# A change to a kernel

A Trainium2 kernel in raw Bass. Each change is traced through the code before it is run; then its result is given, and at the end why.

## The inputs

The reference program's inputs, by name, type and shape:

~~~text
L0_attn_x: float32 [2, 2048, 256]
L0_attn_Wq1: float32 [256, 256]
L0_attn_Wq2: float32 [256, 256]
L0_attn_Wk1: float32 [256, 256]
L0_attn_Wk2: float32 [256, 256]
L0_attn_Wv: float32 [256, 512]
L0_attn_Wo: float32 [512, 256]
L0_attn_lq1: float32 [16, 16]
L0_attn_lk1: float32 [16, 16]
L0_attn_lq2: float32 [16, 16]
L0_attn_lk2: float32 [16, 16]
L0_ffn_w1_w: float32 [1024, 256]
L0_ffn_w1_s: float32 [1024]
L0_ffn_w2_w: float32 [1024, 256]
L0_ffn_w2_s: float32 [1024]
L0_ffn_h1_w: float32 [1024, 1024]
L0_ffn_h1_s: float32 [1024]
L0_ffn_h2_w: float32 [1024, 1024]
L0_ffn_h2_s: float32 [1024]
L0_ffn_w3_w: float32 [256, 1024]
L0_ffn_w3_s: float32 [256]
~~~

## The kernel

This version passes the check below. Parts that the changes do not touch are left out, as marked.

~~~python
import math
from contextlib import ExitStack
import concourse.bass as bass
from concourse import mybir
F32 = mybir.dt.float32
F32R = mybir.dt.float32r
BF16 = mybir.dt.bfloat16
I32 = mybir.dt.int32
ACT = mybir.ActivationFunctionType
ALU = mybir.AluOpType
AXIS = mybir.AxisListType
BATCH, SEQ, EMBED = 2, 2048, 256
HEADS, HEAD_DIM = 16, 16
VALUE_DIM = 2 * HEAD_DIM
HIDDEN = 1024
TOKENS = BATCH * SEQ
PARTS = 128
TILE = 512
SUBS = TILE // PARTS
TILES = TOKENS // TILE
BLOCKS = TOKENS // PARTS
EC = EMBED // PARTS
HC = HIDDEN // PARTS
VC = HEADS * VALUE_DIM // PARTS
KEY_BLOCKS = SEQ // PARTS
QUERY_TILES = SEQ // TILE
# ... lines 27 to 31 left out
SCORE_ROWS = 3 * HEAD_DIM
SHIFT_ROWS = 2
STACK_ROWS = SCORE_ROWS + SHIFT_ROWS
HALF_ROWS = 64
ONES_ROW = 32
KINDS = ("q1", "q2", "k1", "k2")
# ... lines 38 to 43 stand in the diff
def ffn_views(whole):
# ... lines 45 to 51 stand in the diff
    ones = nc.dram_tensor("ones", (HALF_ROWS - SCORE_ROWS, TOKENS), F32, kind="Internal").ap()
    diffs = nc.dram_tensor("diffs", (BLOCKS, PARTS, HEADS, VALUE_DIM), F32, kind="Internal").ap()
    with ExitStack() as ctx:
# ... lines 55 to 67 stand in the diff
        attn_sems, attn_credits = attention_sems(finish)
        with ExitStack() as weights:
            whole = weights.enter_context(nc.sbuf_tensor("ffn_r", [PARTS, CHUNKS, CHUNK], F32R))
# ... lines 71 to 81 stand in the diff
        finish_phase(nc, keep, sems, "full", False, ffn_views(whole_w), x, wo, diffs, out)
class Room:
# ... lines 84 to 89 left out
    def sb(self, name, shape, dt=F32):
        return self.ctx.enter_context(self.nc.sbuf_tensor(f"{self.phase}_{name}", shape, dt))
    def twins(self, name, shape):
        with self.nc.sbuf_tensor(f"{self.phase}_{name}_raw", shape, F32) as raw:
            pass
        return raw, self.sb(name, shape, F32R)
    def ps(self, name, shape):
        return self.ctx.enter_context(self.nc.psum_tensor(f"{self.phase}_{name}", shape, F32))
    def sem(self, name):
        return self.ctx.enter_context(self.nc.semaphore(f"{self.phase}_{name}"))
    def block(self):
        return self.ctx.enter_context(self.nc.Block())
def give_credits(eng, credits):
# ... lines 103 to 113 stand in the diff
    with Room(nc, "proj") as room:
        wqk_raw, wqk_low = room.twins("wqk_low", [PARTS, len(KINDS), EC, EMBED])
        wqk = [room.sb("wqk_high", [PARTS, len(KINDS), EC, EMBED], F32R), wqk_low]
# ... lines 117 to 123 stand in the diff
        xt_twins = [room.twins(f"xt{u}_low", [PARTS, EC, TILE]) for u in range(2)]
        xt_raw = [raw for raw, _ in xt_twins]
# ... lines 126 to 136 stand in the diff
        wqk_loaded = [room.sem(f"wqk_loaded{n}") for n in range(len(KINDS))]
        wv_loaded = room.sem("wv_loaded")
        lam_loaded = room.sem("lam_loaded")
        scales_loaded = room.sem("scales_loaded")
        x_loaded = [room.sem(f"x_loaded{u}") for u in range(2)]
        w_loaded = [room.sem(f"w_loaded{n}") for n in range(STAGES)]
# ... lines 143 to 159 left out
        w_rounded = room.sem("w_rounded")
        compared = room.sem("compared")
# ... lines 162 to 164 left out
        copy_stored = [room.sem(f"copy_stored{n}") for n in range(COPIES)]
# ... lines 166 to 169 left out
        cut_high = room.sem("cut_high")
        cut_done = room.sem("cut_done")
        big_ready = room.sem("big_ready")
        big_reduced = room.sem("big_reduced")
        flag_steps = room.sem("flag_steps")
        def value_tile(t, m):
            s = m - (M_TILES - SUBS) if t == 0 else m
            return s if 0 <= s < SUBS else None
# ... lines 178 to 188 stand in the diff
            def load_x(t):
                sp.dma_start(xt_raw[t % 2][:, :, :].rearrange("p c n -> p (c n)"), xt_in[t]).then_inc(x_loaded[t % 2], 16)
            def load_w(k):
                sp.dma_start(stage[k % STAGES][:, :], ffn[k]).then_inc(w_loaded[k % STAGES], 16)
            load_x(0)
# ... lines 194 to 199 stand in the diff
                             v_sb[a][:, 0:HEADS // 2, :, :].rearrange("p h s d -> p (h s d)")).then_inc(preset_stored, 16)
            for t in range(TILES):
                for m in range(M_TILES):
                    n = M_TILES * t + m
                    kind, c = divmod(m, EC)
                    if m == 1 and 1 <= t < LAST:
                        sp.wait_ge(qk_projected, M_TILES * t)
# ... lines 207 to 209 left out
                    sp.dma_start(qk_raw[kind // 2, c * PARTS:(c + 1) * PARTS, kind % 2, bass.ts(t, TILE)], copies[n % COPIES][:, :]).then_inc(copy_stored[n % COPIES], 16)
                    if c == 0:
                        if n == 0:
                            sp.wait_ge(rows_set, 4)
                            sp.dma_start(ones, k0[SCORE_ROWS:HALF_ROWS, :]).then_inc(ones_stored, 16)
                        stack, places = ((q0, QUERY_PLACES), (k0, KEY_PLACES))[kind // 2]
# ... lines 216 to 234 stand in the diff
                pool.memset(v_sb[a][:, 0:HEADS // 2, :, :], value).then_inc(preset_set, 1)
            pool.memset(ident[:, :], 0.0).then_inc(ident_done, 1)
            pool.wait_ge(ident_done, 1)
            pool.affine_select(out=ident[:, :], in_=ident[:, :], compare_op=ALU.not_equal, fill=1.0, base=0,
                               pattern=[[-1, PARTS]], channel_multiplier=1).then_inc(ident_done, 1)
            pool.wait_ge(ident_done, 2)
            for i, (stack, value) in enumerate(((q0, 0.0), (k0, 1.0))):
                for s in range(2):
                    if i + s > 0:
                        pool.wait_ge(rows_set, 2 * i + s)
                    pool.memset(stack[s * HALF_ROWS + ONES_ROW:(s + 1) * HALF_ROWS, :], value).then_inc(rows_set, 1)
# ... lines 246 to 248 left out
                pool.memset(v_sb[u][:, :, :, VALUE_DIM - 1:VALUE_DIM], 1.0).then_inc(ones_done, 1)
            give_credits(pool, later_credits)
# ... lines 251 to 269 stand in the diff
            high_x(0)
            for n in range(len(KINDS)):
                act.wait_ge(wqk_loaded[n], 16)
                nc.scalar.copy(wqk[0][:, n, :, :], wqk_raw[:, n, :, :]).then_inc(wqk_high_done, 1)
            act.wait_ge(wv_centred, 2)
            nc.scalar.copy(wv[0][:, :, :], wv_raw[:, :, :]).then_inc(wv_high_done, 1)
            for t in range(TILES):
                for m in range(M_TILES):
# ... lines 278 to 282 left out
                    nc.scalar.copy(copies[n % COPIES][:, :], qk_ps[n % BANKS][:, :]).then_inc(qk_copied, 1)
                    s = value_tile(t, m)
                    if s is not None:
                        if s == 0:
                            act.wait_ge(ones_done, 2)
                            if t >= 2:
                                act.wait_ge(v_stored[t % 2], 16 * (t // 2))
# ... lines 290 to 305 stand in the diff
                dve.wait_ge(xt_high, t + 1)
                nc.vector.tensor_tensor(xt[t % 2][1][:, :, :], xt_raw[t % 2][:, :, :], xt[t % 2][0][:, :, :].bitcast(F32), ALU.subtract).then_inc(xt_ready, 1)
            def low_w(n):
                dve.wait_ge(wqk_high_done, n + 1)
                nc.vector.tensor_tensor(wqk[1][:, n, :, :], wqk_raw[:, n, :, :], wqk[0][:, n, :, :].bitcast(F32), ALU.subtract).then_inc(wqk_ready, 1)
# ... lines 311 to 317 stand in the diff
                    nc.vector.tensor_tensor(lam_sb[:, 2 * n, :], lam_sb[:, 2 * n, :], lam_sb[:, 2 * n + 1, :], ALU.mult).then_inc(lam_ready, 1)
                dve.wait_ge(lam_ready, 2)
                for n in range(2):
                    nc.vector.tensor_reduce(lam_sum[:, n, :], lam_sb[:, 2 * n, :].rearrange("p (h d) -> p h d", h=HEADS), AXIS.X, ALU.add).then_inc(lam_ready, 1)
            def mark_rows():
                dve.wait_ge(ident_done, 2)
                by_half = ident[:, :].rearrange("p (s r) -> p s r", s=2)
                for which, places in enumerate((QUERY_PLACES, KEY_PLACES)):
                    row = places.index(1) * HEAD_DIM
# ... lines 327 to 329 left out
                nc.vector.scalar_tensor_tensor(keep["low_rows"][:, :], row_sums[:, :, 0], -1.0, row_sums[:, :, 1], ALU.mult, ALU.subtract).then_inc(row_vec, 1)
# ... lines 331 to 336 left out
            nc.vector.scalar_tensor_tensor(wv_raw[:, :, :], wv_mean[:, :].unsqueeze(2).to_broadcast([PARTS, EC * HEADS, VALUE_DIM]),
                                           -1.0 / VALUE_DIM, wv_raw[:, :, :], ALU.mult, ALU.add).then_inc(wv_centred, 1)
            dve.wait_ge(wv_high_done, 1)
            nc.vector.tensor_tensor(wv[1][:, :, :], wv_raw[:, :, :], wv[0][:, :, :].bitcast(F32), ALU.subtract).then_inc(wv_ready, 1)
            for t in range(TILES):
                for m in range(M_TILES):
                    n = M_TILES * t + m
                    which = m // EC // 2
# ... lines 345 to 352 stand in the diff
                        mark_rows()
                    if t == 1 and m == 0:
                        dve.wait_ge(exp_done, 1)
                        nc.vector.scalar_tensor_tensor(keep["neg_lam"][:, :], lam_exp[:, 1, :], -LAM_INIT, lam_exp[:, 0, :], ALU.add, ALU.subtract)
                        dve.wait_ge(row_vec, 4)
                    if m in CUT_AT and t > 0:
                        name = CUT_AT[m]
                        first = 0 if name == "q" else 2 * EC
                        for kind in range(2):
# ... lines 362 to 385 stand in the diff
            for t in range(TILES):
                pe.wait_ge(xt_ready, t + 1)
                for m in range(M_TILES):
                    n = M_TILES * t + m
                    kind, o = divmod(m, EC)
# ... lines 391 to 394 left out
                    for c in range(EC):
                        for i, (a, b) in enumerate(PASSES):
                            last = nc.tensor.matmul(qk_ps[n % BANKS][:, :], wqk[a][:, kind, c, o * PARTS:(o + 1) * PARTS], xt[t % 2][b][:, c, :],
# ... lines 398 to 400 left out
                    if s is not None:
# ... lines 402 to 405 left out
                        for c in range(EC):
                            for i, (a, b) in enumerate(PASSES):
                                last = nc.tensor.matmul(v_ps[s][:, :, :], xt[t % 2][b][:, c, s * PARTS:(s + 1) * PARTS], wv[a][:, c * HEADS:(c + 1) * HEADS, :],
                                                        start=(c == 0 and i == 0), stop=(c == EC - 1 and i == len(PASSES) - 1))
                        last.then_inc(v_projected, 1)
def cut_piece(nc, dve, raw, stack, high, low_rows, made_high, i, made):
    nc.vector.tensor_copy(high, raw).then_inc(made_high, 1)
    dve.wait_ge(made_high, i + 1)
    nc.vector.scalar_tensor_tensor(stack, high.bitcast(F32), low_rows, raw, ALU.mult, ALU.add).then_inc(made, 1)
# ... lines 415 to 435 stand in the diff
def more_head_buffers(room, heads):
    u = len(heads["v"])
    for name in ("q", "k"):
        raw, stack = room.twins(f"{name}{u}", [PARTS, TOKENS])
        heads[f"{name}_raw"].append(raw)
        heads[name].append(stack)
    heads["v"].append(room.sb(f"v{u}", [PARTS, BLOCKS, VALUE_DIM]))
def load_shift(dma, q, shift, sem, h, cols):
    for s in range(2):
        row = s * HALF_ROWS + SCORE_ROWS
        dma(q[row:row + SHIFT_ROWS, cols], shift[:, h, s, cols]).then_inc(sem, 16)
MAX_CHUNKS = [(qb, s, c) for qb in range(KEY_BLOCKS) for s in range(2) for c in range(qb // SUBS + 1)]
MAX_BANKS = 4
MAX_CUTS = 3
MAX_STORES = 2 * 16
def maximum_sems(room):
    sems = {name: room.sem(f"max_{name}") for name in
# ... lines 453 to 455 left out
def maximum_phase(nc, keep, sems, heads, qk_raw, shift, ones):
    CHUNKS = MAX_CHUNKS
    NCH = len(CHUNKS)
    BANKS = MAX_BANKS
    CUTS = MAX_CUTS
# ... lines 461 to 463 left out
    raws = (heads["q_raw"][1], heads["k_raw"][1])
    const_done, loaded, halved, scored, bank_free, reduced, row_ready, transposed, cut, stored, first_loaded = (
        sems[name] for name in ("const_done", "loaded", "halved", "scored", "bank_free", "reduced", "row_ready", "transposed", "cut", "stored", "first_loaded"))
    with Room(nc, "max") as room:
# ... lines 468 to 477 left out
        def _(pool):
            exact = pool.value_load(keep["exact"][0:1, 0:1])
            with pool.If(exact != 0):
# ... lines 481 to 485 left out
                pool.affine_select(out=ident_b[:, :], in_=ident_b[:, :], compare_op=ALU.not_equal, fill=1.0, base=0,
                                   pattern=[[-1, PARTS]], channel_multiplier=1).then_inc(const_done, 1)
        @block.sync
        def _(sp):
            exact = sp.value_load(keep["exact"][0:1, 0:1])
# ... lines 491 to 497 stand in the diff
                        for s in range(2):
                            sp.dma_start(shift[:, h, s, b * SEQ:(b + 1) * SEQ].rearrange("a (r n) -> r a n", n=PARTS),
                                         neg_parts[s * KEY_BLOCKS:(s + 1) * KEY_BLOCKS, :, :].bitcast(F32)).then_inc(stored, 16)
                sp.wait_ge(stored, STORES + STORES * HEADS * BATCH)
                load_shift(sp.dma_start, heads["q"][0][:, :].bitcast(F32), shift, first_loaded, 0, slice(0, TOKENS - TILE))
# ... lines 503 to 505 left out
        def _(pe):
            exact = pe.value_load(keep["exact"][0:1, 0:1])
            with pe.If(exact != 0):
                pe.wait_ge(const_done, 4)
                with pe.Fori(0, HEADS) as h:
                    pe.wait_ge(halved, HALVINGS * h + HALVINGS)
                    for b in range(BATCH):
                        n = h * BATCH + b
                        for m, (qb, s, c) in enumerate(CHUNKS):
                            cols = min(TILE, (qb + 1) * PARTS - c * TILE)
# ... lines 516 to 519 left out
                            last = nc.tensor.matmul(bank[:, 0:cols], q_sb[rows, b * SEQ + qb * PARTS:b * SEQ + (qb + 1) * PARTS],
                                                    k_sb[rows, b * SEQ + c * TILE:b * SEQ + c * TILE + cols], start=True, stop=not on_diagonal)
                            if on_diagonal:
                                last = nc.tensor.matmul(bank[:, cols - PARTS:cols], ident_b[:, :], future[:, :], start=False, stop=True)
# ... lines 524 to 528 left out
        def _(dve):
            exact = dve.value_load(keep["exact"][0:1, 0:1])
            with dve.If(exact != 0):
                nc.vector.memset(chunk_max[:, :, :, :], LOWEST).then_inc(reduced, 1)
                dve.wait_ge(reduced, 1)
                with dve.Fori(0, HEADS) as h:
                    dve.wait_ge(loaded, 16 * STACK_DMAS * h + 16 * STACK_DMAS)
                    for i in range(2 * PIECES):
# ... lines 537 to 543 stand in the diff
                        dve.wait_ge(halved, HALVINGS * h + 2 * i + 2)
                    for b in range(BATCH):
                        n = h * BATCH + b
                        for m, (qb, s, c) in enumerate(CHUNKS):
                            cols = min(TILE, (qb + 1) * PARTS - c * TILE)
# ... lines 549 to 555 left out
                        nc.vector.tensor_scalar(neg[:, :], t_ps[:, :], -1.0, None, ALU.mult).then_inc(cut, 1)
                        dve.wait_ge(cut, CUTS * n + CUTS + 1)
                        nc.vector.tensor_copy(neg_parts[:, 0, :], neg[:, :]).then_inc(cut, 1)
                        dve.wait_ge(cut, CUTS * n + CUTS + 2)
                        nc.vector.tensor_tensor(neg_parts[:, 1, :], neg[:, :], neg_parts[:, 0, :].bitcast(F32), ALU.subtract).then_inc(cut, 1)
PROBS = 4
# ... lines 562 to 573 stand in the diff
        order = list(range(SUBS * t)) + [SUBS * t, SUBS * t + 3]
# ... lines 575 to 577 left out
    END = [max(k for k, (t, _) in enumerate(STEPS) if t == tile) for tile in range(QUERY_TILES)]
# ... lines 579 to 588 left out
    SLOTS = 3
    D = VALUE_DIM
    VEC = 5
    LAST = HEADS - 1
    def window(t, j):
        return max(0, j - SUBS * t) * PARTS
# ... lines 595 to 600 stand in the diff
        recip = room.sb("recip", [PARTS, SUBS * BATCH, 2])
        total = room.sb("total", [PARTS, SUBS * BATCH])
        diff = room.sb("diff", [PARTS, KEY_BLOCKS * BATCH, D])
# ... lines 604 to 618 stand in the diff
                head(h, h % 2, h // 2, h == 0, h == LAST)
        @block.sync
        def _(sp):
# ... lines 622 to 630 stand in the diff
                                 diff[:, :, :].rearrange("p (k b) n -> p k b n", b=BATCH)[:, :, b, :]).then_inc(stored, 16)
            all_heads(head)
            sp.wait_ge(stored, STORES + STORES * HEADS)
        @block.gpsimd
        def _(pool):
            for h in range(HEADS):
                for k, (t, j) in enumerate(STEPS):
# ... lines 638 to 641 left out
                    pool.sem_inc(mask_begun, 1)
# ... lines 643 to 648 stand in the diff
                for n, (k, batches) in enumerate(UNITS):
                    t, j = STEPS[k]
                    off = window(t, j)
                    width = TILE - off
# ... lines 653 to 659 left out
        def _(pe):
# ... lines 661 to 711 left out
            def head(h, u, r, first, last):
# ... lines 713 to 723 left out
        def _(dve):
            def add_shift(t):
                for s in range(2):
                    rows = slice(s * HALF_ROWS + ONES_ROW, (s + 1) * HALF_ROWS)
                    both = q_sb[0][rows, :].rearrange("p (b n) -> p b n", b=BATCH)[:, :, bass.ts(t, TILE)]
                    nc.vector.tensor_scalar(both, both.bitcast(F32), keep["shift_add"][rows, 0:1], None, ALU.add).then_inc(shift_added, 1)
            def finish_query_rows():
                nc.vector.scalar_tensor_tensor(keep["query_rows"][:, :], keep["safe_row"][:, :], -1.0, keep["shift_add"][:, :], ALU.mult, ALU.add).then_inc(shift_ready, 1)
# ... lines 732 to 744 stand in the diff
                dve.wait_ge(probs_free, PROBS + NS * h + END[t] + 1)
# ... lines 746 to 759 left out
                nc.vector.scalar_tensor_tensor(rows[:, :, 0:D - 1], raw[:, :, 1, 0:D - 1], keep["neg_lam"][:, bass.ts(h, 1)], raw[:, :, 0, 0:D - 1], ALU.mult, ALU.add).then_inc(vec, 1)
                dve.wait_ge(vec, v0 + 3)
                nc.vector.tensor_reduce(total[:, :], rows[:, :, 0:D - 1], AXIS.X, ALU.add).then_inc(vec, 1)
                dve.wait_ge(vec, v0 + 4)
                nc.vector.tensor_scalar(rows[:, :, D - 1], total[:, :], -1.0, None, ALU.mult).then_inc(vec, 1)
                dve.wait_ge(vec, v0 + 5)
# ... lines 766 to 772 stand in the diff
            finish_query_rows()
            for h in range(HEADS):
# ... lines 775 to 785 stand in the diff
        block = room.block()
        @block.sync
        def _(sp):
            wide = sp.value_load(keep["wide"][0:1, 0:1])
# ... lines 790 to 814 left out
    ) for which in ("mid", "y")}
# ... lines 816 to 834 left out
def finish_phase(nc, keep, sems, phase, split, weights, x, wo, diffs, out):
# ... lines 836 to 838 left out
    D = VALUE_DIM
    HALF = SUBS // 2
    CUTS = 2 if split else 1
    part_type = F32R if split else F32
    PASSES = [(0, 0), (1, 0), (0, 1)] if split else [(0, 0)]
    with Room(nc, phase) as room:
        wo_p = [room.sb(f"wo{k}", [PARTS, VC, EMBED], part_type) for k in range(CUTS)]
        heads_sb = room.sb("heads", [PARTS, SUBS, HEADS * D])
# ... lines 847 to 853 left out
        xt = [room.sb(f"xt{k}", [PARTS, EC, TILE], part_type) for k in range(CUTS)]
        gate = [room.sb(f"gate{n}", [PARTS, TILE]) for n in range(2)]
        whole = [room.sb(f"whole{n}", [PARTS, TILE]) for n in range(2 * CUTS - 2)]
# ... lines 857 to 863 left out
        ) for which in ("mid", "y")}
# ... lines 865 to 874 left out
        LAST = TILES - 1
# ... lines 876 to 1079 left out
        def _(dve):
# ... lines 1081 to 1165 left out
            def tile(t, u, r, prior, more):
# ... lines 1167 to 1176 left out
                        nc.vector.scalar_tensor_tensor(product, hid_ps[2 * (m % 2) + 1][:, :], keep["s2"][:, m:m + 1], gate[m % 2][:, :],
                                                       ALU.mult, ALU.mult).then_inc(gated, 1)
# ... lines 1179 to 1206 left out
                for s in range(SUBS):
                    dve.wait_ge(y_projected, SUBS * t + s + 1)
                    nc.vector.tensor_tensor(y[:, s, :], y_ps[s % 2][:, s // 2, :], keep["s3"][:, :], ALU.mult).then_inc(y_free, 1)
                    dve.wait_ge(y_free, SUBS * t + 2 * SUBS + s + 1)
                    nc.vector.tensor_tensor(y[:, s, :], y[:, s, :], mid[u][:, s, :], ALU.add).then_inc(y_added, 1)
            def end():
                y_stats(LAST)
# ... lines 1214 to 1220 stand in the diff
    from concourse.bass_utils import run_bass_kernel_spmd
    def rows_first(a):
        return a.reshape(-1, PARTS, a.shape[1]).transpose(1, 0, 2)
# ... lines 1224 to 1227 left out
    laid = {
        "x": x,
        "xt": x.reshape(TILES, TILE, EC, PARTS).transpose(0, 3, 2, 1).reshape(TILES, PARTS, EC * TILE),
        "wqk": np.stack([rows_first(np.asarray(inputs[f"L0_attn_W{kind}"])).reshape(PARTS, EC * EMBED) for kind in KINDS]),
        "wv": rows_first(np.asarray(inputs["L0_attn_Wv"])).reshape(PARTS, EC * HEADS * VALUE_DIM),
# ... lines 1233 to 1239 stand in the diff
    for name, a in laid.items():
        a = np.ascontiguousarray(a)
# ... lines 1242 to 1247 left out
~~~

## The check

Each version is built for the chip and then run in the instruction-level simulator with its race detector on. The run must end, and the outputs must be finite and agree with the reference within bounds. A version can fail by a data race, a semaphore race, a deadlock, NaN or inf, wrong values, a read of memory that it has not written, or a refusal by the build. The simulator fills memory that was never written with NaN and refuses most reads of bytes that still belong to an earlier tile. The race detector takes semaphore waits and drains, with what follows from them, as order. Queue order serves between TensorE's matmuls and transposes, except in the row-tile case below; on another engine it does not order a compute instruction's write after an earlier compute instruction's read, whatever the distance. It also counts as data races, when nothing orders them, two engines on one PSUM bank and 32-partition quadrant, reads included; two matmuls from different row tiles of one tiling mode into one bank and quadrant; and two Pool instructions in which different Q7 cores both read or both write the same 16 partitions, the cores being counted from each operand's start partition. A wait on an engine's compute instruction covers its earlier compute instructions. Most reads of SBUF or PSUM bytes last written under another tensor's name are refused, padding included.

## Change 1, to the kernel above

~~~diff
--- before.py
+++ after.py
@@ -38,6 +38,7 @@
 CHUNK = HIDDEN
 FFN_CHUNKS = {"w1t": (0, 2), "w2t": (2, 4), "h1t": (4, 12), "h2t": (12, 20), "w3t": (20, 22)}
 CHUNKS = 22
+EARLY_CHUNKS = 7
 LAYERS = 2 * HC
 SAFE_BOUND = 30.0
 BOUND_MARGIN = 1.02
@@ -45,7 +46,7 @@
     views = {name: whole[:, a:b, :] for name, (a, b) in FFN_CHUNKS.items()}
     views["w3t"] = views["w3t"].rearrange("p a (c e) -> p (a c) e", e=EMBED)
     return views
-def layer_kernel(nc, x, xt, wqk, wv, wo, lq1, lk1, lq2, lk2, ffn, s1, s2, hs1, hs2, s3, out):
+def layer_kernel(nc, x, xt, wqk, wv, wo, lq1, lk1, lq2, lk2, ffn, scales, s3, out):
     qk_raw = nc.dram_tensor("qk_raw", (2, EMBED, 2, TOKENS), F32, kind="Internal").ap()
     values = nc.dram_tensor("values", (HEADS, PARTS, BLOCKS, VALUE_DIM), F32, kind="Internal").ap()
     shift = nc.dram_tensor("shift", (SHIFT_ROWS, HEADS, 2, TOKENS), F32, kind="Internal").ap()
@@ -55,13 +56,15 @@
         def sb(name, shape, dt=F32):
             return ctx.enter_context(nc.sbuf_tensor(name, shape, dt))
         keep = dict(
-            s1=sb("s1", [PARTS, HC]), s2=sb("s2", [PARTS, HC]), hs1=sb("hs1", [PARTS, HC]), hs2=sb("hs2", [PARTS, HC]),
+            scales=sb("scales", [PARTS, 4, HC]), counts=sb("counts", [PARTS, 2 * CHUNKS]), wide_col=sb("wide_col", [PARTS, 2]),
             s3=sb("s3", [PARTS, EMBED]),
             ident=sb("ident", [PARTS, PARTS]), neg_lam=sb("neg_lam", [PARTS, HEADS]),
             bound=sb("bound", [PARTS, 2]), exact=sb("exact", [PARTS, 1], I32), wide=sb("wide", [PARTS, 1], I32),
             low_rows=sb("low_rows", [PARTS, 2]), shift_row=sb("shift_row", [PARTS, 1]), safe_row=sb("safe_row", [PARTS, 1]),
             shift_add=sb("shift_add", [PARTS, 1]), query_rows=sb("query_rows", [PARTS, 1]),
         )
+        for n, name in enumerate(("s1", "s2", "hs1", "hs2")):
+            keep[name] = keep["scales"][:, n, :]
         finish = ctx.enter_context(Room(nc, "finish"))
         sems, finish_credits = finish_sems(finish)
         max_sems, max_credits = maximum_sems(finish)
@@ -71,11 +74,11 @@
             rounded = ffn_views(whole)
             with Room(nc, "heads") as room:
                 heads = first_head_buffers(room)
-                project_phase(nc, keep, whole, heads, xt, wqk, wv, (lq1, lk1, lq2, lk2), ffn, (s1, s2, hs1, hs2, s3),
+                project_phase(nc, keep, whole, heads, xt, wqk, wv, (lq1, lk1, lq2, lk2), ffn, (scales, s3),
                               qk_raw, values, shift, ones, finish_credits + max_credits + attn_credits)
                 more_head_buffers(room, heads)
                 maximum_phase(nc, keep, max_sems, heads, qk_raw, shift, ones)
-                attention_phase(nc, keep, attn_sems, heads, qk_raw, shift, ones, values, diffs)
+                attention_phase(nc, keep, attn_sems, heads, qk_raw, shift, ones, values, ffn, whole, diffs)
             finish_phase(nc, keep, sems, "split", True, rounded, x, wo, diffs, out)
         whole_w = sb("ffn_f", [PARTS, CHUNKS, CHUNK])
         load_weights_phase(nc, keep, ffn, whole_w)
@@ -103,11 +106,11 @@
     for sem, n in credits:
         eng.sem_inc(sem, n)
 def project_phase(nc, keep, rounded, heads, xt_in, wqk_in, wv_in, lam_in, ffn, ffn_s, qk_raw, values, shift, ones, later_credits):
-    s1, s2, hs1, hs2, s3 = ffn_s
+    scales, s3 = ffn_s
     M_TILES = len(KINDS) * EC
     BANKS = 4
-    COPIES = 4
-    STAGES = 3
+    COPIES = 6
+    STAGES = 2
     PASSES = [(0, 0), (1, 0), (0, 1)]
     LAST = TILES - 1
     q0, k0, v0, spare = heads["q_raw"][0], heads["k_raw"][0], heads["v"][0], heads["spare"]
@@ -117,7 +120,7 @@
         wv_raw, wv_low = room.twins("wv_low", [PARTS, EC * HEADS, VALUE_DIM])
         wv = [room.sb("wv_high", [PARTS, EC * HEADS, VALUE_DIM], F32R), wv_low]
         wv_mean = room.sb("wv_mean", [PARTS, EC * HEADS])
-        lam_sb = spare[:, :].bitcast(F32).rearrange("p (n c) -> p n c", n=4)
+        lam_sb = spare[:, :, :].bitcast(F32).rearrange("p n (m c) -> p (n m) c", m=2)
         lam_sum = room.sb("lam_sum", [PARTS, 2, HEADS])
         lam_exp = room.sb("lam_exp", [PARTS, 2, HEADS])
         row_sums = room.sb("row_sums", [PARTS, 2, 2])
@@ -126,11 +129,10 @@
         xt = [[room.sb(f"xt{u}_high", [PARTS, EC, TILE], F32R), low] for u, (_, low) in enumerate(xt_twins)]
         copies = [room.sb(f"copies{n}", [PARTS, TILE]) for n in range(COPIES)]
         biggest = room.sb("biggest", [PARTS, 2, M_TILES // 2, TILES])
-        big_col = room.sb("big_col", [PARTS, 3])
-        big_all = room.sb("big_all", [PARTS, 3])
+        big_col = room.sb("big_col", [PARTS, 2])
+        big_all = room.sb("big_all", [PARTS, 2])
         v_sb = [room.sb(f"v{u}", [PARTS, HEADS, SUBS, VALUE_DIM]) for u in range(2)]
         stage = [room.sb(f"stage{n}", [PARTS, CHUNK]) for n in range(STAGES)]
-        counts = room.sb("counts", [PARTS, CHUNKS])
         ident = keep["ident"]
         qk_ps = [room.ps(f"qk_ps{n}", [PARTS, TILE]) for n in range(BANKS)]
         v_ps = [room.ps(f"v_ps{s}", [PARTS, HEADS, VALUE_DIM]) for s in range(SUBS)]
@@ -178,11 +180,9 @@
         def copy_free(n):
             m = n % COPIES
             return 16 * (n // COPIES) * (1 + len(QUERY_PLACES) * (m % EC == 0))
-        CHUNK_AT = {0: 0, 1: 1, 2: 2}
+        CHUNK_AT = 1
         X_AT = 4
         CUT_AT = {3: "q", 4: "k"}
-        def chunks_of(t):
-            return range(3 * t, min(3 * t + 3, CHUNKS))
         block = room.block()
         @block.sync
         def _(sp):
@@ -194,6 +194,10 @@
             load_x(1)
             for k in range(STAGES):
                 load_w(k)
+            for n, v in enumerate(lam_in):
+                sp.dma_start(lam_sb[:, n, :], v.rearrange("h d -> (h d)").partition_broadcast(PARTS)).then_inc(lam_loaded, 16)
+            sp.dma_start(keep["s3"][:, :], s3.partition_broadcast(PARTS)).then_inc(scales_loaded, 16)
+            sp.dma_start(keep["scales"][:, :, :].rearrange("p n c -> p (n c)"), scales).then_inc(scales_loaded, 16)
             sp.wait_ge(preset_set, 2)
             for a in range(SHIFT_ROWS):
                 sp.dma_start(shift[a].rearrange("h s n -> (h s n)").rearrange("(p n) -> p n", p=PARTS),
@@ -216,19 +220,19 @@
                         for place in range(len(places)):
                             row = (kind % 2) * HALF_ROWS + place * HEAD_DIM
                             sp.dma_start(stack[row:row + HEAD_DIM, bass.ts(t, TILE)], copies[n % COPIES][0:HEAD_DIM, :]).then_inc(copy_stored[n % COPIES], 16)
-                    if m - 2 in CHUNK_AT and 3 * t + 3 + m - 2 < CHUNKS:
-                        k = 3 * t + 3 + m - 2
-                        sp.wait_ge(compared, k - STAGES + 1)
-                        load_w(k)
+                    if m == CHUNK_AT + 2 and t + STAGES < EARLY_CHUNKS:
+                        sp.wait_ge(compared, t + 1)
+                        load_w(t + STAGES)
                     if value_tile(t, m) == SUBS - 1:
                         sp.wait_ge(v_copied, SUBS * t + SUBS)
                         sp.dma_start(values[:, :, bass.ts(t, SUBS), :].rearrange("h p s d -> p h (s d)"),
                                      v_sb[t % 2][:, :, :, :].rearrange("p h s d -> p h (s d)")).then_inc(v_stored[t % 2], 16)
             sp.wait_ge(ones_stored, 16)
+            sp.wait_ge(scales_loaded, 16 * 2)
             for u in range(2):
                 sp.wait_ge(v_stored[u], 16 * (TILES // 2))
-            for n in range(COPIES):
-                sp.wait_ge(copy_stored[n], copy_free(M_TILES * TILES + n))
+            for n in range(M_TILES * TILES, M_TILES * TILES + COPIES):
+                sp.wait_ge(copy_stored[n % COPIES], copy_free(n))
         @block.gpsimd
         def _(pool):
             for a, value in enumerate((1.0, 0.0)):
@@ -251,19 +255,13 @@
             for t in range(TILES):
                 pool.wait_ge(v_copied, SUBS * t + SUBS)
                 pool.tensor_copy(v0[:, bass.ts(t, SUBS), :], v_sb[t % 2][:, 0, :, :]).then_inc(v0_copied, 1)
-            pool.wait_ge(big_ready, 2)
+            pool.wait_ge(big_ready, 1)
             pool.partition_all_reduce(big_all[:, :], big_col[:, :], PARTS, bass.bass_isa.ReduceOp.max).then_inc(big_reduced, 1)
         @block.scalar
         def _(act):
             for n in range(len(KINDS)):
                 act.dma_start(wqk_raw[:, n, :, :].rearrange("p c e -> p (c e)"), wqk_in[n]).then_inc(wqk_loaded[n], 16)
             act.dma_start(wv_raw[:, :, :].rearrange("p g d -> p (g d)"), wv_in).then_inc(wv_loaded, 16)
-            for n, v in enumerate(lam_in):
-                act.dma_start(lam_sb[:, n, :], v.rearrange("h d -> (h d)").partition_broadcast(PARTS)).then_inc(lam_loaded, 16)
-            act.dma_start(keep["s3"][:, :], s3.partition_broadcast(PARTS)).then_inc(scales_loaded, 16)
-            with nc.allow_non_contiguous_dma(reason="small vectors of scales"):
-                for name, s in (("s1", s1), ("s2", s2), ("hs1", hs1), ("hs2", hs2)):
-                    act.dma_start(keep[name][:, :], s.rearrange("(c p) -> p c", p=PARTS)).then_inc(scales_loaded, 16)
             def high_x(t):
                 act.wait_ge(x_loaded[t % 2], 16 * (t // 2) + 16)
                 nc.scalar.copy(xt[t % 2][0][:, :, :], xt_raw[t % 2][:, :, :]).then_inc(xt_high, 1)
@@ -290,16 +288,14 @@
                                 act.wait_ge(v0_copied, t - 1)
                         act.wait_ge(v_projected, SUBS * t + s + 1)
                         nc.scalar.copy(v_sb[t % 2][:, :, s, 0:VALUE_DIM - 1], v_ps[s][:, :, 0:VALUE_DIM - 1]).then_inc(v_copied, 1)
-                    if m in CHUNK_AT and 3 * t + CHUNK_AT[m] < CHUNKS:
-                        k = 3 * t + CHUNK_AT[m]
-                        act.wait_ge(w_loaded[k % STAGES], 16 * (k // STAGES) + 16)
-                        nc.scalar.copy(rounded[:, k, :], stage[k % STAGES][:, :]).then_inc(w_rounded, 1)
+                    if m == CHUNK_AT and t < EARLY_CHUNKS:
+                        act.wait_ge(w_loaded[t % STAGES], 16 * (t // STAGES) + 16)
+                        nc.scalar.copy(rounded[:, t, :], stage[t % STAGES][:, :]).then_inc(w_rounded, 1)
                     if m == X_AT and t < LAST:
                         high_x(t + 1)
                     if (t, m) == (0, M_TILES - 1):
                         act.wait_ge(lam_ready, 4)
                         nc.scalar.activation(lam_exp[:, :, :], lam_sum[:, :, :], ACT.Exp).then_inc(exp_done, 1)
-            act.wait_ge(scales_loaded, 16 * 5)
         @block.vector
         def _(dve):
             def low_x(t):
@@ -311,7 +307,7 @@
             def compare(k):
                 dve.wait_ge(w_rounded, k + 1)
                 nc.vector.scalar_tensor_tensor(stage[k % STAGES][:, :], rounded[:, k, :].bitcast(F32), 1.0, stage[k % STAGES][:, :],
-                                               ALU.mult, ALU.not_equal, accum_out=counts[:, k:k + 1]).then_inc(compared, 1)
+                                               ALU.mult, ALU.not_equal, accum_out=keep["counts"][:, k:k + 1]).then_inc(compared, 1)
             def lam_products():
                 dve.wait_ge(lam_loaded, 16 * 4)
                 for n in range(2):
@@ -345,8 +341,8 @@
                     dve.wait_ge(qk_copied, n + 1)
                     nc.vector.tensor_reduce(biggest[:, which, m % (M_TILES // 2), bass.ts(t, 1)], copies[n % COPIES][:, :], AXIS.X, ALU.max,
                                             apply_absolute_value=True).then_inc(qk_measured, 1)
-                    if m in CHUNK_AT and 3 * t + CHUNK_AT[m] < CHUNKS:
-                        compare(3 * t + CHUNK_AT[m])
+                    if m == CHUNK_AT and t < EARLY_CHUNKS:
+                        compare(t)
                     if t == 0 and m == 5:
                         lam_products()
                     if t == 0 and m == 6:
@@ -362,24 +358,21 @@
                             made = M_TILES * (t - 1) + first + kind * EC
                             dve.wait_ge(copy_stored[made % COPIES], copy_free(made + COPIES))
                         i = 2 * (t - 1) + (name == "k")
-                        cut_piece(nc, dve, heads[f"{name}_raw"][0][:, bass.ts(t - 1, TILE)], heads[name][0][:, bass.ts(t - 1, TILE)], spare[:, bass.ts(i % 2, TILE)],
+                        cut_piece(nc, dve, heads[f"{name}_raw"][0][:, bass.ts(t - 1, TILE)], heads[name][0][:, bass.ts(t - 1, TILE)], spare[:, 0, :],
                                   keep["low_rows"][:, (name == "k"):(name == "k") + 1], cut_high, i, cut_done)
                     if m == X_AT + 1 and t < LAST:
                         low_x(t + 1)
-            dve.wait_ge(compared, CHUNKS)
-            nc.vector.tensor_reduce(big_col[:, 2:3], counts[:, :], AXIS.X, ALU.add).then_inc(big_ready, 1)
             dve.wait_ge(qk_measured, TILES * M_TILES)
             nc.vector.tensor_reduce(big_col[:, 0:2], biggest[:, :, :, :].rearrange("p w m t -> p w (m t)"), AXIS.X, ALU.max).then_inc(big_ready, 1)
             dve.wait_ge(big_reduced, 1)
             bound = keep["bound"]
             nc.vector.tensor_tensor(bound[:, 0:1], big_all[:, 0:1], big_all[:, 1:2], ALU.mult).then_inc(flag_steps, 1)
-            nc.vector.tensor_scalar(keep["wide"][:, :], big_all[:, 2:3], 0.0, None, ALU.is_gt).then_inc(flag_steps, 1)
             dve.wait_ge(flag_steps, 1)
             nc.vector.tensor_scalar(bound[:, 1:2], bound[:, 0:1], HEAD_DIM * BOUND_MARGIN, None, ALU.mult).then_inc(flag_steps, 1)
-            dve.wait_ge(flag_steps, 3)
+            dve.wait_ge(flag_steps, 2)
             nc.vector.tensor_scalar(keep["exact"][:, :], bound[:, 1:2], SAFE_BOUND / SCALE, None, ALU.is_gt).then_inc(flag_steps, 1)
             nc.vector.scalar_tensor_tensor(keep["safe_row"][:, :], bound[:, 1:2], SAFE_BOUND / SCALE, keep["shift_row"][:, :], ALU.is_le, ALU.mult).then_inc(flag_steps, 1)
-            dve.wait_ge(flag_steps, 5)
+            dve.wait_ge(flag_steps, 4)
             nc.vector.scalar_tensor_tensor(keep["shift_add"][:, :], bound[:, 1:2], -1.0, keep["safe_row"][:, :], ALU.mult, ALU.mult).then_inc(flag_steps, 1)
         @block.tensor
         def _(pe):
@@ -415,21 +408,21 @@
     dve.wait_ge(made, i + 1)
 QUERY_PLACES = (0, 0, 1)
 KEY_PLACES = (0, 1, 0)
-PIECE = 1024
+PIECE = TILE
 PIECES = TOKENS // PIECE
 STACK_DMAS = 2 * (len(QUERY_PLACES) + len(KEY_PLACES) + 2)
-def load_stacks(dma, q, k, qk_raw, ones, sem, head, query_ones):
+def load_stacks(dma, q, k, qk_raw, ones, sem, head, query_ones, cols):
     for which, stack, places in ((0, q, QUERY_PLACES), (1, k, KEY_PLACES)):
         for s in range(2):
             for n in range(len(places)):
                 row = s * HALF_ROWS + n * HEAD_DIM
-                dma(stack[row:row + HEAD_DIM, :], qk_raw[which, bass.ts(head, HEAD_DIM), s, :]).then_inc(sem, 16)
+                dma(stack[row:row + HEAD_DIM, cols], qk_raw[which, bass.ts(head, HEAD_DIM), s, cols]).then_inc(sem, 16)
             row = s * HALF_ROWS + (query_ones, SCORE_ROWS)[which]
-            dma(stack[row:(s + 1) * HALF_ROWS, :], ones[0:(s + 1) * HALF_ROWS - row, :]).then_inc(sem, 16)
+            dma(stack[row:(s + 1) * HALF_ROWS, cols], ones[0:(s + 1) * HALF_ROWS - row, cols]).then_inc(sem, 16)
 def first_head_buffers(room):
     heads = dict(
         q_raw=[], q=[], k_raw=[], k=[], v=[],
-        spare=room.sb("spare", [PARTS, PIECE], F32R),
+        spare=room.sb("spare", [PARTS, 2, PIECE], F32R),
     )
     more_head_buffers(room, heads)
     return heads
@@ -491,7 +484,7 @@
             with sp.If(exact != 0):
                 with sp.Fori(0, HEADS) as h:
                     sp.wait_ge(scored, 1 + h * BATCH * NCH)
-                    load_stacks(sp.dma_start, *raws, qk_raw, ones, loaded, h, SCORE_ROWS)
+                    load_stacks(sp.dma_start, *raws, qk_raw, ones, loaded, h, SCORE_ROWS, slice(0, TOKENS))
                     for b in range(BATCH):
                         n = h * BATCH + b
                         sp.wait_ge(cut, CUTS * n + 2 * CUTS)
@@ -537,7 +530,7 @@
                         which, piece = divmod(i, PIECES)
                         stack = (q_sb, k_sb)[which][:, bass.ts(piece, PIECE)]
                         raw = raws[which][:, bass.ts(piece, PIECE)]
-                        high = heads["spare"][:, :]
+                        high = heads["spare"][:, 0, :]
                         nc.vector.tensor_copy(high, raw).then_inc(halved, 1)
                         dve.wait_ge(halved, HALVINGS * h + 2 * i + 1)
                         nc.vector.scalar_tensor_tensor(stack, high.bitcast(F32), keep["low_rows"][:, which:which + 1], raw, ALU.mult, ALU.add).then_inc(halved, 1)
@@ -562,12 +555,12 @@
 def attention_sems(room):
     sems = {name: room.sem(f"attn_{name}") for name in
             ("scored", "exp_done", "mask_begun", "masked", "probs_free", "sums_copied", "turned", "sums_bank_free", "vec", "diff_ready", "stored",
-             "shift_ready", "shift_added", "cut_high", "cut_done")}
-    for name in ("stacks_loaded", "values_loaded"):
-        sems[name] = [room.sem(f"attn_{name}{u}") for u in range(2)]
+             "shift_ready", "shift_added", "cut_high", "cut_done", "w_loaded", "w_rounded", "compared", "wide_ready", "wide_reduced")}
+    sems["values_loaded"] = [room.sem(f"attn_values_loaded{u}") for u in range(2)]
+    sems["stacks_loaded"] = [[room.sem(f"attn_stacks_loaded{u}{b}") for b in range(BATCH)] for u in range(2)]
     credits = [(sems["probs_free"], PROBS), (sems["sums_bank_free"], 2), (sems["turned"], 1), (sems["stored"], 16 * BATCH)]
     return sems, credits
-def attention_phase(nc, keep, sems, heads, qk_raw, shift, ones, values, diffs):
+def attention_phase(nc, keep, sems, heads, qk_raw, shift, ones, values, ffn, rounded, diffs):
     STEPS = [(0, j) for j in (0, 2, 3, 1)]
     for t in range(1, QUERY_TILES):
         third = SUBS * t // 3
@@ -595,6 +588,7 @@
     with Room(nc, "attn") as room:
         q_sb, k_sb, v_sb, spare = (heads[name] for name in ("q", "k", "v", "spare"))
         q_raw, k_raw = heads["q_raw"], heads["k_raw"]
+        stage = spare[:, 1, :].bitcast(F32)
         probs = [room.sb(f"probs{n}", [PARTS, BATCH, 2, TILE]) for n in range(PROBS)]
         sums_sb = room.sb("sums_sb", [PARTS, TILE])
         raw = room.sb("raw", [PARTS, SUBS * BATCH, 2, D])
@@ -604,15 +598,19 @@
         s_ps = [room.ps(f"s_ps{n}", [PARTS, 2, TILE]) for n in range(SLOTS)]
         sums_ps = [room.ps(f"sums_ps{n}", [PARTS, TILE]) for n in range(2)]
         (scored, exp_done, mask_begun, masked, probs_free, sums_copied, turned, sums_bank_free, vec, diff_ready, stored,
-         shift_ready, shift_added, cut_high, cut_done, stacks_loaded, values_loaded) = (sems[name] for name in (
+         shift_ready, shift_added, cut_high, cut_done, w_loaded, w_rounded, compared, wide_ready, wide_reduced, stacks_loaded, values_loaded) = (sems[name] for name in (
              "scored", "exp_done", "mask_begun", "masked", "probs_free", "sums_copied", "turned", "sums_bank_free", "vec", "diff_ready", "stored",
-             "shift_ready", "shift_added", "cut_high", "cut_done", "stacks_loaded", "values_loaded"))
+             "shift_ready", "shift_added", "cut_high", "cut_done", "w_loaded", "w_rounded", "compared", "wide_ready", "wide_reduced",
+             "stacks_loaded", "values_loaded"))
         STORES = 16 * BATCH
-        HEAD_DMAS = STACK_DMAS + 2
         TAIL = 2
-        CUT_ORDER = [(name, piece) for piece in (0, 2, 1, 3) for name in ("k", "q")]
+        CUT_ORDER = [(name, piece) for piece in range(PIECES) for name in ("k", "q")]
         CUTS = len(CUT_ORDER)
-        EARLY_CUTS = 4
+        EARLY_CUTS = CUTS // BATCH
+        HALVES = 2 * (CHUNKS - EARLY_CHUNKS)
+        def half_chunk(n):
+            k, half = divmod(n, 2)
+            return EARLY_CHUNKS + k, bass.ts(half, PIECE)
         block = room.block()
         def all_heads(head):
             for h in range(HEADS):
@@ -622,9 +620,16 @@
             def head(h, u, r, first, last):
                 if not last:
                     sp.wait_ge(probs_free, PROBS + NS * h)
-                    load_stacks(sp.dma_start, q_raw[1 - u], k_raw[1 - u], qk_raw, ones, stacks_loaded[1 - u], h + 1, STACK_ROWS)
-                    load_shift(sp.dma_start, q_raw[1 - u], shift, stacks_loaded[1 - u], h + 1, slice(0, TOKENS))
+                    load_shift(sp.dma_start, q_raw[1 - u], shift, stacks_loaded[1 - u][0], h + 1, slice(0, TOKENS))
+                    for b in range(BATCH):
+                        load_stacks(sp.dma_start, q_raw[1 - u], k_raw[1 - u], qk_raw, ones, stacks_loaded[1 - u][b], h + 1, STACK_ROWS, slice(b * SEQ, (b + 1) * SEQ))
                     sp.dma_start(v_sb[1 - u][:, :, :], values[h + 1]).then_inc(values_loaded[1 - u], 16)
+                for n in (2 * h, 2 * h + 1):
+                    if n < HALVES:
+                        if n > 0:
+                            sp.wait_ge(compared, n)
+                        k, cols = half_chunk(n)
+                        sp.dma_start(stage, ffn[k, :, cols]).then_inc(w_loaded, 16)
                 sp.wait_ge(diff_ready, NT * h + NT)
                 for b in range(BATCH):
                     sp.dma_start(diffs[b * KEY_BLOCKS:(b + 1) * KEY_BLOCKS, :, h, :].rearrange("k p n -> p k n"),
@@ -643,6 +648,9 @@
                     corner = probs[k % PROBS][:, :, :, off:off + PARTS].rearrange("p b s n -> p (b s) n")
                     pool.affine_select(out=corner, in_=corner, compare_op=ALU.is_ge, fill=0.0, base=0,
                                        pattern=[[0, 2 * BATCH], [1, PARTS]], channel_multiplier=-1).then_inc(masked, 1)
+                    if h == LAST and k == END[1]:
+                        pool.wait_ge(wide_ready, 1)
+                        pool.partition_all_reduce(keep["wide_col"][:, 1:2], keep["wide_col"][:, 0:1], PARTS, bass.bass_isa.ReduceOp.max).then_inc(wide_reduced, 1)
         @block.scalar
         def _(act):
             for h in range(HEADS):
@@ -732,13 +740,26 @@
                 dve.wait_ge(shift_ready, 1)
                 nc.vector.tensor_tensor(keep["query_rows"][:, :], keep["query_rows"][:, :], keep["low_rows"][:, 0:1], ALU.add).then_inc(shift_ready, 1)
                 dve.wait_ge(shift_ready, 2)
-            def cut_stacks(h, u, first, last):
-                if first == 0:
-                    dve.wait_ge(stacks_loaded[u], 16 * HEAD_DMAS * ((h + 1) // 2))
-                for i in range(first, last):
+            def cut_stacks(h, u, b):
+                dmas = STACK_DMAS + (2 if b == 0 else 0)
+                dve.wait_ge(stacks_loaded[u][b], 16 * dmas * ((h + 1) // 2))
+                for i in range(b * EARLY_CUTS, (b + 1) * EARLY_CUTS):
                     name, piece = CUT_ORDER[i]
                     low_rows = keep["query_rows"][:, 0:1] if name == "q" else keep["low_rows"][:, 1:2]
-                    cut_piece(nc, dve, heads[f"{name}_raw"][u][:, bass.ts(piece, PIECE)], heads[name][u][:, bass.ts(piece, PIECE)], spare[:, :], low_rows, cut_high, TAIL + CUTS * (h - 1) + i, cut_done)
+                    cut_piece(nc, dve, heads[f"{name}_raw"][u][:, bass.ts(piece, PIECE)], heads[name][u][:, bass.ts(piece, PIECE)], spare[:, 0, :], low_rows, cut_high, TAIL + CUTS * (h - 1) + i, cut_done)
+            def round_half(n):
+                k, cols = half_chunk(n)
+                dve.wait_ge(w_loaded, 16 * n + 16)
+                nc.vector.tensor_copy(rounded[:, k, cols], stage).then_inc(w_rounded, 1)
+                dve.wait_ge(w_rounded, n + 1)
+                nc.vector.scalar_tensor_tensor(stage, rounded[:, k, cols].bitcast(F32), 1.0, stage, ALU.mult, ALU.not_equal,
+                                               accum_out=keep["counts"][:, EARLY_CHUNKS + n:EARLY_CHUNKS + n + 1]).then_inc(compared, 1)
+            def sum_counts():
+                dve.wait_ge(compared, HALVES)
+                nc.vector.tensor_reduce(keep["wide_col"][:, 0:1], keep["counts"][:, 0:EARLY_CHUNKS + HALVES], AXIS.X, ALU.add).then_inc(wide_ready, 1)
+            def set_wide():
+                dve.wait_ge(wide_reduced, 1)
+                nc.vector.tensor_scalar(keep["wide"][:, :], keep["wide_col"][:, 1:2], 0.0, None, ALU.is_gt)
             def tile(h, t):
                 n = NT * h + t
                 bank = sums_ps[t % 2]
@@ -766,7 +787,7 @@
                 dve.sem_inc(diff_ready, 1)
             add_shift(0)
             for i, name in enumerate(("q", "k")):
-                cut_piece(nc, dve, heads[f"{name}_raw"][0][:, bass.ts(TILES - 1, TILE)], heads[name][0][:, bass.ts(TILES - 1, TILE)], spare[:, bass.ts(i, TILE)],
+                cut_piece(nc, dve, heads[f"{name}_raw"][0][:, bass.ts(TILES - 1, TILE)], heads[name][0][:, bass.ts(TILES - 1, TILE)], spare[:, 0, :],
                           keep["low_rows"][:, i:i + 1], cut_high, i, cut_done)
             for t in range(1, QUERY_TILES):
                 add_shift(t)
@@ -775,11 +796,19 @@
                 tile(h, 0)
                 tile(h, 1)
                 if h < LAST:
-                    cut_stacks(h + 1, 1 - h % 2, 0, EARLY_CUTS)
+                    cut_stacks(h + 1, 1 - h % 2, 0)
+                else:
+                    sum_counts()
                 tile(h, 2)
                 if h < LAST:
-                    cut_stacks(h + 1, 1 - h % 2, EARLY_CUTS, CUTS)
+                    cut_stacks(h + 1, 1 - h % 2, 1)
+                else:
+                    set_wide()
+                if 2 * h < HALVES:
+                    round_half(2 * h)
                 tile(h, 3)
+                if 2 * h + 1 < HALVES:
+                    round_half(2 * h + 1)
 def load_weights_phase(nc, keep, ffn, whole):
     with Room(nc, "wide") as room:
         loaded = room.sem("loaded")
@@ -1214,7 +1243,7 @@
                 norm_apply("y", LAST, y)
             all_tiles(dve, begin, tile, end)
 SMALL = ["L0_attn_lq1", "L0_attn_lk1", "L0_attn_lq2", "L0_attn_lk2"]
-SCALES = ["L0_ffn_w1_s", "L0_ffn_w2_s", "L0_ffn_h1_s", "L0_ffn_h2_s", "L0_ffn_w3_s"]
+SCALES = ["L0_ffn_w1_s", "L0_ffn_w2_s", "L0_ffn_h1_s", "L0_ffn_h2_s"]
 def kernel(**inputs):
     import numpy as np
     import concourse.bacc as bacc
@@ -1233,7 +1262,8 @@
         "wo": np.asarray(inputs["L0_attn_Wo"]),
         **{name: np.asarray(inputs[name]) for name in SMALL},
         "ffn": np.concatenate([chunks(name) for name in ("w1", "w2", "h1", "h2", "w3")]),
-        **{name: np.asarray(inputs[name]) for name in SCALES},
+        "scales": np.concatenate([np.asarray(inputs[name]).reshape(HC, PARTS).T for name in SCALES], axis=1),
+        "s3": np.asarray(inputs["L0_ffn_w3_s"]),
     }
     nc = bacc.Bacc("TRN2", target_bir_lowering=False, num_devices=1)
     arrays, args = {}, []
~~~

### Trace

1. Hunks in order.
- `EARLY_CHUNKS = 7`. The signature of `layer_kernel` takes `scales` and `s3` in place of five scale vectors.
- `keep` gains `scales` [128,4,8], `counts` [128,44] and `wide_col` [128,2]; `s1`..`hs2` become views of `scales`. `attention_phase` now receives `ffn` and `whole`.
- Projection: `COPIES` 4 to 6, `STAGES` 3 to 2. `lam_sb` is a view of a three-dimensional `spare`; `big_col` and `big_all` shrink to 2 columns; one weight chunk per token tile; lam and scale loads move to SP; flag counts change.
- `PIECE` 1024 to 512, and `load_stacks` takes `cols`.
- Maximum phase: `spare[:, 0, :]` and full-width `cols`.
- Attention: new semaphores, `stacks_loaded` per batch, `stage = spare[:, 1, :]`, `CUT_ORDER` of 16, half chunks 0..29 rounded on VectorE, a Pool reduction in the last head, and `set_wide`.
- Host: `scales` is laid out by numpy.

2. Copies ring of 6. `copy_free(n)` is `16 * (n // COPIES) * (1 + 3 * (m % EC == 0))` with m = n % 6. Each tile with c == 0 makes 1+3 stores, the others 1. Since 8 and 6 are both even, the parity of n % 6 equals that of c. n=0: 0. n=6 (buffer 0, one earlier use): 64. n=62 (buffer 2, earlier uses 2,8,..,56 = 10): 640. These agree. The final waits cover n = 64..69: buffers 4 and 5 with n//6 = 10 (4,10,..,58 is ten uses), buffers 0..3 with 11, in total 20+44 = 64 tiles. In the cut wait, `made` is always even (first 0 or 4, plus 0 or 2), so `copy_free(made + 6)` is 64*(made//6+1), exactly its four stores. ScalarE's own waits are in left-out lines.

3. Staging ring of 2. Initially chunks 0 and 1 are loaded. At (t,3), `sp.wait_ge(compared, t + 1)` precedes `load_w(t + STAGES)` for t = 0..4, loading 2..6. ScalarE at (t,1) waits `16 * (t // 2) + 16`: t=0 gives 16, t=6 gives 64, and buffer 0 has loads 0,2,4,6, which makes 64. VectorE `compare(t)` waits `w_rounded` t+1, which ScalarE issues at its own (t,1). Can SP block something VectorE needs before `compare(t)`? All stores of tiles up to (t,1) precede the (t,3) wait in SP order, so no cycle appears.

4. `lam_sb`: [128,2,512] seen as [128,4,256], with 256 = 16*16 values per vector. Is it alive when `spare[:, 0, :]` is overwritten by the first cut at t=1, m=3? VectorE waits `exp_done` 1 at t=1, m=0, and ScalarE waits `lam_ready` 4 before that Exp, so the reductions have completed. The four broadcasts all land before `wait_ge(lam_loaded, 64)`.

5. Both cuts now use the same spare half. Does the copy of cut i+1 overwrite `high` while cut i reads it? `cut_piece` ends with `dve.wait_ge(made, i + 1)`, a completion wait, so the next write is ordered. This holds for the tail cuts too.

6. Flags. `big_ready` has one increment and Pool waits 1. `flag_steps`: product 1, margin 2, exact and safe_row 4; the waits are 1, 2, 4. The removed `scales_loaded` wait of 80 on ScalarE is replaced by 32 on SP for two DMAs. `scales`: each of four vectors reshaped (8,128) and transposed is [128,8], concatenated [128,32]; column n*8+c, partition p holds value c*128+p, as before. The dictionary order ffn, scales, s3 matches the signature.

7. Space: two more copies add 4 KiB, one stage fewer gives 4 KiB back. `keep` grows by about 184 bytes, and no printed lines allow a total in the finish phase.

8. Maximum phase: 16 pieces of 512, two `halved` increments each. `HALVINGS` is defined in a left-out line, so whether it follows `PIECES` is not visible.

9. Stack loading. Head h+1: two shift DMAs and 16 stack DMAs on batch 0's semaphore, 16 on batch 1's. `dmas` = 18 and 16. Head 1: factor (1+1)//2 = 1; head 2: 3//2 = 1; head 15: 8. The shift DMAs span all tokens and are counted on batch 0, which VectorE waits on before batch 1. Cuts 0..7 are pieces 0..3 = columns 0..2047, exactly batch 0. The row set is complete: 0..47, 48..49, 50..63 for q, and 48..63 by ones for k. Cut indices: 2+16*(h-1)+i; head 1 starts at 2, after the tail cuts. The TensorE wait on `cut_done` is left out. It matters, because the old order put both batches' first halves in the early group, but all cuts are issued before `tile(h, 3)`.

10. Half chunks. SP in head h: n=2h waits `compared` 2h; n=2h+1 waits 2h+1. VectorE does `round_half(2h)` after the batch-1 cuts and `round_half(2h+1)` after tile 3. h=0: load 0 unguarded into spare half 1, whose last user is `lam_sb` in the projection block; tail cuts touch half 0. Load 1 waits for compare 0. h=7: loads 14 and 15 wait 14 and 15. h=14: 28 and 29. h=15: none. Only one load is in flight, so `w_loaded` 16n+16 cannot be met by another DMA. `tensor_copy` then `wait_ge(w_rounded, n + 1)` orders the same-engine read that the DRAIN does not make safe. Overwriting `stage` waits on `compared`.

11. Does SP's wait on `compared` 2h+1 form a ring? That rounding needs tile 2 and both cuts, whose loads SP issued earlier in the same head. The stores of diff need tile 3, which needs no later SP work; the previous head's stores are already issued. The order closes.

12. Chunks: k = 7 + n//2 covers 7..21, with 0..6 from projection. Counts columns 0..6 and 7..36 are summed as `0:EARLY_CHUNKS + HALVES` = 0:37, all written.

13. Last head. VectorE does `sum_counts` after `tile(15, 1)`; Pool waits `wide_ready` at k == END[1] after issuing that step's mask. `tile(15,1)` needs probs of END[1], whose mask precedes the wait. Does it also need TensorE transposes issued after a masked step of tile 2? Those would be held by Pool. The transposes' place in TensorE order is left out, as are the lines before `mask_begun` and the full step order. In the printed part tile order ends in `SUBS * t + 3`, a diagonal step, so the guarded block is most likely reached. This remains the main deadlock question. `set_wide` comes after tile 2, and Pool no longer depends on it.

14. Operands: `partition_all_reduce` reads and writes SBUF only, at distinct columns; `wide_col[:, 0:1]` is written by `sum_counts` first and waited on. `keep["wide"]` is now written in attention, and its printed reader is in a later block.

15. Weighing: every printed count balances. The riskiest new access is the SP DMA into `stage`, closed by `sp.wait_ge(compared, n)`. Residual risks are a ring through Pool's `wide_ready` wait, a TensorE `cut_done` wait tied to the old order, and space. A pass is forecast.

Verdict before the run: it passes the check (chance of passing: 77 in 100).

### Result

The version passed the check.

## Why change 1 passed

A near version deadlocked:

~~~text
DeadlockException: Deadlock detected!
simulate(): machine quiescent with 5 timeline(s) still parked — deadlock:
  The program has branches, so an instruction said to be still to come may never run.
  Core 0: SP is stuck at I-344 (EventSemaphore): proj_copy_stored4 (Sem217) is 640 and must be >= 704. Everything found on this core that adds to it has run; SP I-316 (DMACopy, kernel.py:222) is the last in program order.
[cut]
~~~

From that version to this one:

~~~diff
--- before.py
+++ after.py
@@ -232,6 +232,6 @@
             for u in range(2):
                 sp.wait_ge(v_stored[u], 16 * (TILES // 2))
-            for n in range(COPIES):
-                sp.wait_ge(copy_stored[n], copy_free(M_TILES * TILES + n))
+            for n in range(M_TILES * TILES, M_TILES * TILES + COPIES):
+                sp.wait_ge(copy_stored[n % COPIES], copy_free(n))
         @block.gpsimd
         def _(pool):
~~~

The easiest place to break is the end of the projection's SP queue, because `COPIES` goes from 4 to 6 while there are 8 * 8 = 64 copies and 6 does not divide 64.

Buffers 0 to 3 are used 11 times, buffers 4 and 5 ten times. An even buffer gets four stores per use, so `copy_stored[4]` ends at 16 * 10 * 4 = 640.

The near version looped `for n in range(COPIES)` and waited on `copy_stored[n]` for `copy_free(M_TILES * TILES + n)`. At n = 4 that is `copy_free(68)`: 68 % 6 = 2, 68 // 6 = 11, so 16 * 11 * 4 = 704. The message says the same: `proj_copy_stored4` "is 640 and must be >= 704", with every increment run. At n = 0 it asked `copy_stored[0]` for only 640 of its 704, too weak a wait. With 4 buffers, 64 % 4 = 0, so index and buffer agreed.

Here `copy_stored[n % COPIES], copy_free(n)` takes both from the same n. 64 and 65 ask buffers 4 and 5 for 640 and 160; 66 to 69 ask buffers 0 to 3 for 704, 176, 704 and 176. Each is that buffer's exact total. The rule that a wait needs a reachable count comes from the code's counts and the message.

The trace in hindsight. The forecast was right. Step 2 decided it: it ran the final waits over n = 64..69 and matched them with ten and eleven uses, 20+44 = 64. Its list of residual risks put Pool and TensorE above this count, although the near version broke here.

The pass settles, for the simulator, two doubts that rested on left-out lines: the TensorE wait on `cut_done` in step 9, and the ring through Pool's `wide_ready` wait in step 13. It does not by itself settle `HALVINGS` in step 8: the waits that use it stand under `If(exact != 0)`, and nothing printed says whether the check took that branch. It also settles the space total left open in step 7. The two doubts about waits are not settled for a chip.

To carry over. When a ring's buffer count changes, recompute the drain after the loop: the semaphore index and its target must belong to the same buffer, above all when the new count does not divide the number of uses.
